# A change to a kernel

A Trainium2 kernel in raw Bass. Each change is traced through the code before it is run; then its result is given, and at the end why.

## The inputs

From the reference program:

~~~python
kernel_name = 'mk_macaron_d1_jaxref_r4_7d5bcb'
_drawn_inputs = setup_inputs
def setup_inputs(seed: int=0):
    np.random.seed(seed)
    _w = jnp.asarray
    def _L0_attn_setup():
        import jax, jax.numpy as jnp
        import numpy as np
        LOCAL_RADIUS = 127
        TOKENS_PER_BLOCK = 16
        NEG = -1000000000.0
        def _concat_3_blocks(x):
            p = jnp.pad(x, [(0, 0), (1, 1), (0, 0), (0, 0), (0, 0)])
            return jnp.concatenate([p[:, :-2], p[:, 1:-1], p[:, 2:]], axis=2)
        def _softmax_with_extra_logit(x, axis=-1):
            m = jnp.maximum(jax.lax.stop_gradient(x.max(axis, keepdims=True)), 0)
            unnorm = jnp.exp(x - m)
            denom = unnorm.sum(axis, keepdims=True) + jnp.exp(-m)
            return unnorm / denom
        key = jax.random.key(seed)
        ks = jax.random.split(key, 5)
        B, L, D, H, dh = (2, 1024, 256, 16, 64)
        return {'x': jax.random.normal(ks[0], (B, L, D), jnp.float32), 'Wq': jax.random.normal(ks[1], (D, H, dh), jnp.float32) * 0.02, 'Wk': jax.random.normal(ks[2], (D, H, dh), jnp.float32) * 0.02, 'Wv': jax.random.normal(ks[3], (D, H, dh), jnp.float32) * 0.02, 'Wo': jax.random.normal(ks[4], (H, dh, D), jnp.float32) * 0.02}
    _L0_attn_in = _L0_attn_setup()
    def _L0_ffn_setup():
        import jax, jax.numpy as jnp
        import numpy as np
        EPS = 1e-08
        def _ternary_linear(x, w):
            alpha = jnp.mean(jnp.abs(w))
            w_t = jnp.sign(w) * (jnp.abs(w) > 0.5 * alpha).astype(w.dtype)
            w_q = w + jax.lax.stop_gradient(w_t - w)
            d = x.shape[-1]
            rms = jnp.sqrt(jnp.sum(x * x, axis=-1, keepdims=True)) / jnp.sqrt(jnp.asarray(d, x.dtype))
            x_norm = x / (rms + EPS)
            return jnp.einsum('bsd,fd->bsf', x_norm, w_q)
        key = jax.random.key(seed)
        k1, k2, k3 = jax.random.split(key, 3)
        d_model, d_ff = (256, 1024)
        B, S = (4, 1024)
        x = jax.random.normal(k1, (B, S, d_model), dtype=jnp.float32)
        w_up = jax.random.normal(k2, (d_ff, d_model), dtype=jnp.float32) * 0.02
        w_down = jax.random.normal(k3, (d_model, d_ff), dtype=jnp.float32) * 0.02
        return {'x': x, 'w_up': w_up, 'w_down': w_down}
    _L0_ffn_in = _L0_ffn_setup()
    _d = {'L0_attn_x': _L0_attn_in['x'], 'L0_attn_Wq': _L0_attn_in['Wq'], 'L0_attn_Wk': _L0_attn_in['Wk'], 'L0_attn_Wv': _L0_attn_in['Wv'], 'L0_attn_Wo': _L0_attn_in['Wo'], 'L0_ffn_w_up': _L0_ffn_in['w_up'], 'L0_ffn_w_down': _L0_ffn_in['w_down']}
    _x0 = _d['L0_attn_x']
    _d['L0_attn_x'] = jax.random.normal(jax.random.fold_in(jax.random.key(seed), 1), (4, 2048, 256), dtype=_x0.dtype)
    del _x0
    return _d
def setup_inputs(seed=0):
    import zlib
    import numpy as np
    out = dict(_drawn_inputs(seed))
    spreads = {}
    factors = {'L0_attn_Wq': 2.959, 'L0_attn_Wk': 3.139}
    for name, (base, spread) in spreads.items():
        noise = np.random.default_rng([zlib.crc32(name.encode()), seed]).standard_normal(out[name].shape)
        drawn = base * np.exp(spread * noise) if base else spread * noise
        out[name] = jnp.asarray(drawn.astype(out[name].dtype))
    for name, factor in factors.items():
        out[name] = (out[name] * factor).astype(out[name].dtype)
    return out
~~~

## The kernel

This version passes the check below. Parts that the changes do not touch are left out, as marked.

~~~python
import concourse.bass as bass
import numpy as np
from concourse import mybir
from contextlib import ExitStack
F32 = mybir.dt.float32
# ... lines 6 to 11 stand in the diff
AX_XY = mybir.AxisListType.XY
RMAX = bass.bass_isa.ReduceOp.max
RADD = bass.bass_isa.ReduceOp.add
P = 128
# ... lines 16 to 19 left out
H, DH = 16, 64
HD = H * DH
NPAIR = H // 2
# ... lines 23 to 28 left out
GROUP = 16
GPB = P // GROUP
LN_EPS = 1e-5
RMS_EPS = 1e-8
# ... lines 33 to 38 stand in the diff
        def sb(name, shape, dt):
            return ctx.enter_context(nc.sbuf_tensor(name, shape, dt))
        self.x = sb("x_resident", [P, FRONT + NBLK + BEHIND, D], F32)
        self.w_up = sb("w_up_ternary_T", [P, KD, FF], F16)
        self.w_down = sb("w_down_ternary_T", [P, NF, D], F16)
# ... lines 44 to 50 stand in the diff
        self.qk_scale = sb("qk_scale", [P, 1], F32)
        self.neg_qk_scale = sb("neg_qk_scale", [P, 1], F32)
        self.vo_scale = sb("vo_scale", [P, 1], F32)
    def block(self, n):
        return self.x[:, FRONT + n, :] if isinstance(n, int) else self.x[:, bass.ds(n + FRONT, 1), :].rearrange("p a d -> p (a d)")
def prepare(nc, w, x_in, wq, wk, wv, wo, w_up, w_down):
    with ExitStack() as ctx:
        def sb(name, shape, dt):
            return ctx.enter_context(nc.sbuf_tensor(name, shape, dt))
        def sem(name):
            return ctx.enter_context(nc.semaphore(name))
# ... lines 62 to 64 left out
        tern_up = sb("tern_up", [P, NF, D], F16)
        tern_down = sb("tern_down", [P, KD, FF], F16)
        positive = sb("positive", [P, NF * D], F16)
# ... lines 68 to 75 left out
        turned = [ctx.enter_context(nc.psum_tensor(f"turned{i}", [P, 4, P], F16)) for i in range(2)]
        up_loaded, down_loaded, raw_loaded = sem("up_loaded"), sem("down_loaded"), [sem(f"raw_{n}_loaded") for n in "qkvo"]
        x_loaded = sem("first_x_loaded")
        pool_step, consts_ready = sem("pool_step"), sem("consts_ready")
# ... lines 80 to 100 left out
        def _(pool):
            for t in (w.ident32, w.ident16, w.mask):
# ... lines 103 to 105 left out
            for t in (w.ident32, w.ident16):
                nc.gpsimd.affine_select(out=t[:], in_=t[:], compare_op=ALU.not_equal, fill=1.0, base=0,
                                        pattern=[[-1, P]], channel_multiplier=1).then_inc(consts_ready, 1)
            nc.gpsimd.affine_select(out=w.group16[:], in_=w.group16[:], compare_op=ALU.is_ge, fill=0.0,
                                    base=0, pattern=[[-GROUP, GPB]], channel_multiplier=1).then_inc(pool_step, 1)
            pool.wait_ge(pool_step, 5)
# ... lines 112 to 122 stand in the diff
            nc.gpsimd.partition_all_reduce(wmax_all[:], wmax[:], P, RMAX).then_inc(wmax_everywhere, 1)
        @block.vector
        def _(dve):
            steps = [0]
# ... lines 127 to 144 left out
            for n, (src, dst) in enumerate(((raw_up, tern_up), (raw_down, tern_down))):
# ... lines 146 to 148 left out
                nc.vector.scalar_tensor_tensor(out=flat_out, in0=flat_in, scalar=thr[:, n:n + 1], in1=positive[:],
                                               op0=ALU.is_gt, op1=ALU.subtract).then_inc(tern_ready, 1)
# ... lines 151 to 161 left out
            step(nc.vector.scalar_tensor_tensor(out=w.qk_scale[:], in0=pow2[:, 0:1], scalar=DH ** -0.5,
                                                in1=pow2[:, 1:2], op0=ALU.mult, op1=ALU.mult))
            nc.vector.tensor_scalar(w.neg_qk_scale[:], w.qk_scale[:], -1.0, None, ALU.mult)
            nc.vector.tensor_tensor(w.vo_scale[:], pow2[:, 2:3], pow2[:, 3:4], ALU.mult)
            for n, dst in enumerate([*w.wqkv, w.wo]):
                flat = dst[:].rearrange("p s a b -> p s (a b)")
                dve.wait_ge(high_ready, n + 1)
                nc.vector.scalar_tensor_tensor(out=flat[:, LO], in0=raw[n][:], scalar=inv2[:, n:n + 1],
# ... lines 170 to 176 stand in the diff
                    pe.wait_ge(turn_copied, n - 1)
                for j in range(4):
                    m = (4 * n + j) % 16
                    if n < 4:
                        k, f = divmod(m, NF)
                        src = tern_up[:, f, k * P:(k + 1) * P]
                    else:
                        f, k = divmod(m, KD)
                        src = tern_down[:, k, f * P:(f + 1) * P]
                    last = nc.tensor.transpose(turned[n % 2][:, j, :], src, w.ident16[:])
                last.then_inc(turn_done, 1)
        @block.scalar
        def _(act):
            up = w.w_up[:].rearrange("p k f -> p (k f)")
            down = w.w_down[:].rearrange("p f d -> p (f d)")
            for n in range(8):
                act.wait_ge(turn_done, n + 1)
                dst = (up if n < 4 else down)[:, (n % 4) * 512:(n % 4 + 1) * 512]
                nc.scalar.activation(dst, turned[n % 2][:].rearrange("p a b -> p (a b)"),
                                     ACT.Copy).then_inc(turn_copied, 1)
            act.wait_ge(inv2_ready, 1)
            for n, dst in enumerate([*w.wqkv, w.wo]):
                nc.scalar.activation(dst[:, HI].rearrange("p a b -> p (a b)"), raw[n][:], ACT.Copy,
                                     scale=inv2[:, n:n + 1]).then_inc(high_ready, 1)
def ffn_phase(nc, w, x_in=None, out=None):
    first = x_in is not None
    tag = "a" if first else "c"
    with ExitStack() as ctx:
        def sb(name, shape, dt):
            return ctx.enter_context(nc.sbuf_tensor(f"{name}_{tag}", shape, dt))
        def psum(name, shape, dt=F32):
            return ctx.enter_context(nc.psum_tensor(f"{name}_{tag}", shape, dt))
        def sem(name):
            return ctx.enter_context(nc.semaphore(f"{name}_{tag}"))
# ... lines 211 to 219 left out
        xt = [[sb(f"xT{s}{b}", [P, KD, TOK], F16) for b in range(2)] for s in "hl"]
        h = sb("h", [P, NF, TOK], F32)
        hs = [[sb(f"h{s}{b}", [P, NF, TOK], F16) for b in range(2)] for s in "hl"]
# ... lines 223 to 235 left out
        xn2s = [sb(f"x_normed2{s}", [P, TB, D], F16) for s in "hl"]
# ... lines 237 to 245 left out
        turned, xhi_ready, xlo_ready = sem("turned"), sem("xhi_ready"), sem("xlo_ready")
# ... lines 247 to 253 left out
        def separate(eng):
            eng.sem_inc(passed, 1)
        block = ctx.enter_context(nc.Block())
        def tiles(eng, step):
            step(0, 0)
            step(1, 1)
            with eng.Fori(1, NTILE // 2 - 1) as pair:
                step(pair * 2, 0)
                step(pair * 2 + 1, 1)
            for t in range(NTILE - 2, NTILE + (2 if first else 1)):
                step(t, t % 2)
# ... lines 265 to 267 left out
        def _(sp):
            if first:
                src = x_in.rearrange("b (n p) d -> p (b n) d", p=P)
                def load(t, b):
                    if not known(t) or t >= PRELOADED + 2:
                        sp.wait_ge(x_loaded[b], (t - b) * 8 - 16)
                        separate(sp)
# ... lines 275 to 282 left out
            if out is not None:
                dst = out.rearrange("b (n p) d -> p (b n) d", p=P)
                with sp.Fori(0, NTILE) as t:
                    sp.wait_ge(y_added, t * TB + TB)
                    separate(sp)
# ... lines 288 to 291 left out
        def _(pool):
# ... lines 293 to 299 left out
            def h_lo(t, b, c):
# ... lines 301 to 303 left out
                f = slice(2 * c, 2 * c + 2)
                nc.gpsimd.tensor_tensor(hs[LO][b][:, f], h[:, f], hs[HI][b][:, f],
                                        ALU.subtract).then_inc(hlo_ready, 1)
            def step(t, b):
                busy = not known(t) or t < NTILE
                earlier = first and (not known(t) or t >= 2)
                if known(t) and t == 0:
                    if first:
                        pool.sem_inc(xn2lo_ready, 1)
# ... lines 313 to 324 left out
                if earlier:
                    pool.wait_ge(xn2hi_ready, t - 1)
                    pool.wait_ge(g_done, t - 1)
                    nc.gpsimd.tensor_tensor(xn2s[LO][:], xn2[:], xn2s[HI][:], ALU.subtract).then_inc(xn2lo_ready, 1)
# ... lines 329 to 331 left out
            tiles(pool, step)
        @block.vector
        def _(dve):
            count = {"base": 0, "n": 0}
            def step_of(ins):
                count["n"] += 1
                ins.then_inc(dve_step, 1)
                dve.wait_ge(dve_step, count["base"] + count["n"])
            def normalise_begin(t, b):
                if first and (not known(t) or t >= PRELOADED):
                    dve.wait_ge(x_loaded[b], (t - b) * 8)
                    separate(dve)
# ... lines 344 to 346 left out
                separate(dve)
# ... lines 348 to 354 left out
            def normalise_end(t):
# ... lines 356 to 360 left out
                if not known(t) or t >= 1:
                    dve.wait_ge(turned, t * 2)
# ... lines 363 to 365 left out
            def x_lo(t, b):
                for k in range(KD):
                    dve.wait_ge(xhi_ready, t * 2 + k + 1)
                    nc.vector.tensor_tensor(xt[LO][b][:, k], xT_ps[:, k], xt[HI][b][:, k],
# ... lines 370 to 394 left out
            def second_begin(t):
                dve.wait_ge(y_added, t * TB + TB)
                separate(dve)
# ... lines 398 to 400 left out
                separate(dve)
# ... lines 402 to 411 left out
            def g_split(t):
                dve.wait_ge(g_done, t + 2)
                at = (slice(t * TB * GPB, (t + 1) * TB * GPB) if known(t) else bass.ds(t * (TB * GPB), TB * GPB))
                step_of(nc.vector.tensor_copy(w.g[:, :, HI, at], g_ps[:]))
                nc.vector.tensor_tensor(w.g[:, :, LO, at], g_ps[:], w.g[:, :, HI, at],
                                        ALU.subtract).then_inc(g_copied, 1)
            def step(t, b):
# ... lines 419 to 422 left out
                if known(t) and t == 0:
                    if first:
                        dve.sem_inc(g_copied, 1)
# ... lines 426 to 457 left out
            with dve.Fori(1, NTILE // 2 - 1) as pair:
                count["base"], count["n"] = (pair - 1) * per_round + before, 0
# ... lines 460 to 462 left out
            count["base"], count["n"] = before + per_round * (NTILE // 2 - 2), 0
# ... lines 464 to 466 left out
        def _(pe):
            def turn(t):
                for k in range(KD):
# ... lines 470 to 475 left out
                    last.then_inc(turned, 1)
            def up(t, b, pair):
                if pair == 0:
                    pe.wait_ge(xlo_ready, t * 2 + 2)
                for f in (2 * pair, 2 * pair + 1):
# ... lines 481 to 483 left out
                    for k in range(KD):
                        for s in (HI, LO):
# ... lines 486 to 496 left out
            def down(t, b, c):
# ... lines 498 to 500 left out
                for f in range(NF):
                    if c == 0 and f % 2 == 0:
                        pe.wait_ge(hlo_ready, t * 4 + f // 2 + 1)
                    for s in (HI, LO):
# ... lines 505 to 508 left out
            def side(t):
                pe.wait_ge(xn2lo_ready, t + 2)
                pe.wait_ge(g_copied, t + 1)
                for k in range(KD):
                    for c in range(TB):
                        for s in (HI, LO):
                            last = nc.tensor.matmul(g_ps[:, k, c * GPB:(c + 1) * GPB],
                                                    xn2s[s][:, c, k * P:(k + 1) * P], w.group16[:],
                                                    start=(s == HI), stop=(s == LO))
                last.then_inc(g_done, 1)
            def step(t, b):
                if known(t) and t == 0:
                    if first:
                        pe.sem_inc(g_done, 1)
# ... lines 523 to 535 left out
            tiles(pe, step)
        @block.scalar
        def _(act):
            def x_hi(t, b):
                for k in range(KD):
                    act.wait_ge(turned, t * 2 + k + 1)
                    if not known(t) or t >= 2:
                        act.wait_ge(up_done, (t - 1) * NF)
                    nc.scalar.activation(xt[HI][b][:, k], xT_ps[:, k], ACT.Copy).then_inc(xhi_ready, 1)
            def hidden(t, b, pair):
# ... lines 546 to 550 left out
                both = slice(2 * pair, 2 * pair + 2)
# ... lines 552 to 554 left out
                nc.scalar.activation(hs[HI][b][:, both], h[:, both], ACT.Copy).then_inc(hhi_ready, 1)
# ... lines 556 to 558 left out
            def step(t, b):
                if known(t) and t == 0:
                    x_hi(0, 0)
                for pair in range(4):
# ... lines 563 to 566 left out
                    if pair == 1 and first and (not known(t) or t >= 2):
                        act.wait_ge(xn2_ready, (t - 1) * TB)
                        act.wait_ge(g_done, t - 1)
                        nc.scalar.activation(xn2s[HI][:], xn2[:], ACT.Copy).then_inc(xn2hi_ready, 1)
            tiles(act, step)
def attention_phase(nc, w):
    V1, Q0, XTR, Q1, K0, YT1, K1, OUTP, YT0, V0 = PLAIN = range(10)
    SK0, SK1, SV0, SV1 = range(10, 14)
    FIRST_ORDER = [SK1, V1, Q0, XTR, Q1, SV1, K0, YT1, K1, OUTP, YT0, V0]
    LAST_ORDER = [V1, Q0, XTR, Q1, K0, YT1, K1, OUTP, SK0, YT0, V0, SV0]
# ... lines 577 to 581 left out
    LAST_SIDE = {13: SK0, 15: SV0}
    TURNS = (XTR, YT1, YT0)
    KEYS, QUERIES, VALUES = (K0, K1, SK0, SK1), (Q0, Q1), (V0, V1, SV0, SV1)
    SECOND = (K1, Q1, V1, SK1, SV1, YT1)
    N_PIECES = {k: 1 if k in TURNS else 4 if k == OUTP else 2 for k in range(14)}
    NI = len(PLAIN)
    RING = 4
    SIDE = RING
    U = RING * H
    ROUNDS = BLK_PER_BATCH // RING
    DUPS = 4 * 16
    STATS_SLOT, NORM_SLOT = 12, 13
    TURN_LAG, PV_LAG = 2, 3
    PRE = [(XTR, 0), (K0, 0), (K1, 0), (XTR, 1), (V0, 0), (V1, 0), (K0, 1), (K1, 1), (V0, 1), (Q0, 0), (Q1, 0),
           (SV0, 0), (SK0, 0)]
    PRE_ORDER = [kind for kind, _ in PRE]
    PRE_ITEMS = len(PRE)
    PRE_KEYS = sum(kind in KEYS for kind in PRE_ORDER)
    with ExitStack() as ctx:
        def sb(name, shape, dt):
            return ctx.enter_context(nc.sbuf_tensor(name, shape, dt))
        def psum(name, shape, dt=F32):
            return ctx.enter_context(nc.psum_tensor(name, shape, dt))
        def sem(name):
            return ctx.enter_context(nc.semaphore(name))
# ... lines 607 to 610 left out
        rstd = sb("b_rstd", [P, 1], F32)
        xn = sb("b_x_normed", [P, D], F32)
        xt = [sb(f"b_xT{n}", [P, KD, 2, P], F16) for n in range(2)]
        staged = sb("staged", [P, 2, HD], F16)
# ... lines 615 to 622 stand in the diff
        extra = sb("extra_logit", [P, 2, H], F32)
        denom = sb("denominator", [P, H // 2], F32)
        rden = sb("inv_denominator", [P, H // 2], F32)
        y = [sb(f"y{n}", [P, HD // 2], F32) for n in range(2)]
        yt = sb("yT_parts", [P, 2, NPAIR, P], F16)
        score_ps = [psum(f"score_ps{n}", [P, 4 * P]) for n in range(2)]
        turn_ps = [psum(f"turn_ps{n}", [P, 4 * P]) for n in range(2)]
        y_ps = [psum(f"y_ps{n}", [P, HD // 2]) for n in range(2)]
        item_ps = [psum(f"item_ps{n}", [P, 4 * P]) for n in range(2)]
        class Events:
            def __init__(self, name, ahead=0):
                self.sem, self.ahead = sem(name), ahead
            def wait(self, eng, n):
                eng.wait_ge(self.sem, n + 1 + self.ahead)
        scores_done = Events("scores_done", 1)
        max_done = Events("max_done", 2)
        bias_done = Events("bias_done")
        exp_done = Events("exp_done", 2)
# ... lines 641 to 646 stand in the diff
        item_done = sem("item_done")
        hi_done = sem("hi_done")
        lo_done = sem("lo_done")
        var_done, rstd_done, xn_done = sem("b_var_done"), sem("b_rstd_done"), sem("b_xn_done")
        k_copied, q_copied = sem("k_copied"), sem("q_copied")
        dve_step, cleared, half_set = sem("b_dve_step"), sem("b_cleared"), sem("half_set")
# ... lines 653 to 655 left out
        def separate(eng):
            eng.sem_inc(passed, 1)
        class At:
            def __init__(self, b, i):
                self.first, self.last = (isinstance(i, int) and i == 0), (isinstance(i, int) and i == ROUNDS - 1)
                self.round = b * ROUNDS + i
                self.heads = self.round * U
                self.halves = self.round * (2 * RING)
                self.blocks = self.round * RING
                sides = b * 4 + (0 if self.first else 2)
                self.items = self.round * (NI * RING) + (sides + PRE_ITEMS)
                self.his = self.round * ((NI - 1) * RING) + (sides + PRE_ITEMS)
                self.keys = self.round * (2 * RING) + (b * 2 + (PRE_KEYS if self.first else PRE_KEYS + 1))
                self.orders = [PLAIN] * RING
                if self.first:
                    self.orders = [FIRST_ORDER] + [PLAIN] * (RING - 1)
                if self.last:
                    self.orders = [PLAIN] * (RING - 1) + [LAST_ORDER]
# ... lines 674 to 686 left out
            def place(self, j, kind):
# ... lines 688 to 695 left out
        class End(At):
            def __init__(self):
                self.first = self.last = False
                self.heads, self.halves, self.blocks = NBLK * H, NBLK * 2, NBLK
                self.items = PRE_ITEMS + 4 * BATCH + NI * NBLK
                self.his = PRE_ITEMS + 4 * BATCH + (NI - 1) * NBLK
# ... lines 702 to 706 left out
        def side_item(at, j, h):
            if at.first and j == 0:
                return FIRST_SIDE.get(h)
            if at.last and j == RING - 1:
                return LAST_SIDE.get(h)
# ... lines 712 to 715 left out
        def due(at, u):
            j, h = divmod(u, H)
            if u == 0:
                return [] if at.first else [(-1, k) for _, k in finished(at, -1, H - 1)]
            return finished(at, j, h - 1) if h else finished(at, j - 1, H - 1)
        def due_late(at, u):
            return finished(at, RING - 1, H - 1) if at.last and u == U - 1 else []
        def batches(eng, body):
            with eng.Fori(0, BATCH) as b:
                body(At(b, 0), b)
# ... lines 726 to 744 stand in the diff
        def _(sp):
            def copy_keys(slot, c):
                cols = slice(512 * c, 512 * c + 512)
                for parity in range(2):
                    for part in range(2):
                        rows, to = slice(64 * parity, 64 * parity + 64), slice(64 * part, 64 * part + 64)
                        sp.dma_start(kr[to, slot, :, parity, cols], staged[rows, :, cols]).then_inc(k_copied, 16)
            def copy_queries(which, c):
                cols = slice(512 * c, 512 * c + 512)
                for parity in range(2):
                    for part in range(2):
                        rows, to = slice(64 * parity, 64 * parity + 64), slice(64 * part, 64 * part + 64)
                        sp.dma_start(qs[to, which, parity, cols], staged[rows, part, cols]).then_inc(q_copied, 16)
            keys = queries = 0
            for index, (kind, n) in enumerate(PRE):
                if kind in KEYS:
# ... lines 761 to 763 left out
                    copy_keys(SIDE if kind == SK0 else n, int(kind in SECOND))
# ... lines 765 to 771 left out
            def keys_item(at, j, kind, slot, copied):
                sp.wait_ge(lo_done, at.item(j, kind) + 1)
                separate(sp)
                sp.wait_ge(k_copied, copied * DUPS)
                separate(sp)
                copy_keys(slot, int(kind in SECOND))
            def body(at, b):
                for j in range(RING):
                    scores_done.wait(sp, at.heads + H * j - 1)
                    separate(sp)
                    copied = at.keys_before(j)
                    for kind in at.orders[j]:
                        if kind in QUERIES:
                            c = int(kind in SECOND)
                            sp.wait_ge(lo_done, at.item(j, kind) + 1)
                            separate(sp)
                            sp.wait_ge(q_copied, ((at.blocks + j + 1) * 2 + c) * DUPS)
                            separate(sp)
                            copy_queries((j + 1) % 2, c)
                        elif kind in (K0, K1):
                            keys_item(at, j, kind, (j + 2) % RING, copied)
                            copied = copied + 1
                        elif kind in (SK0, SK1):
                            if kind == SK0:
                                scores_done.wait(sp, at.heads + H * j + H // 2 - 1)
                                separate(sp)
                            keys_item(at, j, kind, SIDE, copied)
# ... lines 799 to 803 left out
        def _(pool):
# ... lines 805 to 808 left out
                nc.gpsimd.tensor_tensor(rstd[:], var_eps[:], minus_half[:], ALU.pow).then_inc(rstd_done, 1)
            def body(at, b):
                for u in range(U):
                    j, h = divmod(u, H)
# ... lines 813 to 820 stand in the diff
            for t in (*probs, *pt, yt):
                nc.gpsimd.memset(t[:], 0.0).then_inc(cleared, 1)
            nc.gpsimd.memset(sums[:], 1.0).then_inc(cleared, 1)
            nc.gpsimd.memset(extra[:], 1.0).then_inc(cleared, 1)
            inverse_deviation(2)
            batches(pool, body)
        @block.tensor
        def _(pe):
            def parts(out, left, right, tiles, n):
                for k in tiles:
                    for m, (a, b) in enumerate(((HI, HI), (HI, LO), (LO, HI))):
                        last = nc.tensor.matmul(out, left(k, a), right(k, b), start=(k == 0 and m == 0),
                                                stop=(k == n - 1 and m == 2))
# ... lines 834 to 836 left out
            def project(kind, bank, source, pieces=(0, 1)):
                c = int(kind in SECOND)
                if kind not in VALUES:
                    wt = w.wqkv[1 if kind in KEYS else 0]
                    for r in range(4):
                        if r // 2 in pieces:
                            cols = slice((4 * c + r) * P, (4 * c + r + 1) * P)
                            last = parts(bank[:, r * P:(r + 1) * P], lambda k, s: wt[:, s, k, cols], source, range(KD), KD)
                else:
                    cols = slice(512 * c, 512 * c + 512)
                    last = parts(bank[:], source, lambda k, s: w.wqkv[2][:, s, k, cols], pieces, KD)
# ... lines 848 to 854 left out
            def turn_y(h, e):
                bank = y_ps[h]
                y_done.wait(pe, e)
# ... lines 858 to 870 left out
            def scores(at, u):
                j, h = divmod(u, H)
                pair, parity = divmod(h, 2)
                max_done.wait(pe, at.heads + u - 2)
                if h == 0:
                    pe.wait_ge(k_copied, at.keys_before(j) * DUPS)
                    pe.wait_ge(q_copied, (at.blocks + j + 1) * 2 * DUPS)
                if h == H // 2 and at.first and j == 0:
                    pe.wait_ge(k_copied, (at.keys_before(j) + 1) * DUPS)
# ... lines 880 to 889 stand in the diff
                        last = nc.tensor.matmul(out[:, t * P:(t + n) * P], q, kr[:, slot:slot + n, part, parity, cols],
                                                start=not started, stop=(not todo and part == LO),
                                                skip_group_check=True)
                        started = True
# ... lines 894 to 900 stand in the diff
            def values(at, v):
                j, h = divmod(v, H)
                if h == 0:
# ... lines 904 to 915 stand in the diff
                return lambda k, s: w.g[:, k, s, bass.ts(b, P)]
            def block_item(at, b, j, kind, pieces):
                index = at.item(j, kind)
                bank, gap = at.place(j, kind)
                if kind == XTR:
                    y_done.wait(pe, at.halves + 2 * j - 1)
# ... lines 922 to 934 left out
                elif kind in (SK0, SV0):
# ... lines 936 to 942 left out
            for index, (kind, n) in enumerate(PRE):
# ... lines 944 to 950 left out
                project(kind, pre_bank(index), side_source(0) if kind in (SK0, SV0) else block_source(n))
            def body(at, b):
                for u in range(U):
                    j, h = divmod(u, H)
                    turn_probs(at, u - TURN_LAG)
# ... lines 956 to 963 left out
                        block_item(at, b, j, XTR, (0,))
                    if side in (SK0, SV0, SV1):
                        block_item(at, b, j, side, (0, 1))
                    values(at, u - PV_LAG)
                    for kind, piece in PIECES[h]:
                        if kind in (YT0, YT1):
                            block_item(at, b, j, kind, (piece,))
            pe.wait_ge(cleared, 8)
            pe.wait_ge(y_cleared, 1)
            pe.wait_ge(lo_done, PRE_ITEMS)
            pe.sem_inc(pv_done.sem, 2)
            pe.sem_inc(scores_done.sem, 1)
            batches(pe, body)
            end = End()
            turn_probs(end, -2)
            values(end, -3)
            turn_probs(end, -1)
            values(end, -2)
            values(end, -1)
            turn_y(1, end.halves - 1)
            pe.wait_ge(lo_done, end.items)
            project_out(item_ps[0], end.items)
        def destination(kind, part, xt_parity, slot):
# ... lines 987 to 991 left out
            if kind in VALUES:
                return vr[:, slot, part, 512 * c:512 * c + 512]
# ... lines 994 to 998 left out
        def ring_slot(j, kind):
            return SIDE if kind in (SK0, SK1, SV0, SV1) else (j + (1 if kind == V1 else 2)) % RING
        @block.scalar
        def _(act):
            def high(kind, index, bank, xt_parity, slot, waits=()):
                act.wait_ge(item_done, index + 1)
                for s, n in waits:
                    act.wait_ge(s, n)
                dst, src = destination(kind, HI, xt_parity, slot), result(kind, bank)
                nc.scalar.activation(dst, src, ACT.Copy).then_inc(hi_done, 1)
# ... lines 1009 to 1016 stand in the diff
                         (SK0, 0): [(q_copied, DUPS)],
                         (SV0, 0): [(cleared, 8)]}.get((kind, n), [])
                high(kind, index, pre_bank(index), n % 2, SIDE if kind == SV0 else n, waits)
            def item(at, j, kind):
                if kind == OUTP:
                    return
                copied = at.keys_before(j) if j >= 0 else 0
                starts = at.first and j == 0
                waits = []
# ... lines 1026 to 1035 left out
                if kind == V0:
                    waits = [(pv_done.sem, at.heads + H * j + pv_done.ahead)]
                if kind == SV0:
                    waits = [(pv_done.sem, at.heads + (H * j + H // 2) + pv_done.ahead)]
                if kind == SV1:
                    waits = [(pv_done.sem, at.heads + pv_done.ahead)]
                high(kind, at.item(j, kind), at.place(j, kind)[0], j % 2, ring_slot(j, kind), waits)
            def body(at, b):
                for u in range(U):
                    j, h = divmod(u, H)
                    turned_high(at, u - TURN_LAG)
# ... lines 1047 to 1053 stand in the diff
                        eight = slice(h - 7, h + 1)
                        nc.scalar.activation(extra[:, j % 2, eight], bias[:, j % 2, eight],
                                             ACT.Exp).then_inc(extra_done.sem, 1)
                    for n, kind in due_late(at, u):
                        item(at, n, kind)
            act.sem_inc(exp_done.sem, exp_done.ahead)
            act.sem_inc(extra_done.sem, extra_done.ahead)
            batches(act, body)
            end = End()
            turned_high(end, -2)
            turned_high(end, -1)
            high(YT1, end.items, y_ps[1], 0, 0)
        @block.vector
        def _(dve):
            count = {"base": 0, "n": 0}
            def step(ins):
                count["n"] += 1
                ins.then_inc(dve_step, 1)
                dve.wait_ge(dve_step, count["base"] + count["n"])
            def low(kind, hi_index, bank, xt_parity, slot):
                dve.wait_ge(hi_done, hi_index + 1)
                dst, hi = (destination(kind, part, xt_parity, slot) for part in (LO, HI))
                src = result(kind, bank)
# ... lines 1077 to 1083 stand in the diff
                dve.wait_ge(item_done, index + 1)
                nc.vector.scalar_tensor_tensor(out=w.block(n), in0=bank[:, 0:D], scalar=w.vo_scale[:],
                                               in1=w.block(n), op0=ALU.mult, op1=ALU.add).then_inc(lo_done, 1)
            def statistics(n):
                step(nc.vector.bn_stats(stats[:], w.block(n)))
                separate(dve)
# ... lines 1090 to 1097 left out
            def normalise_y(at, v, items_before):
                j, h = divmod(v, H)
                eight = slice(h - 7, h + 1)
                extra_done.wait(dve, at.halves + 2 * j + half(v))
                step(nc.vector.tensor_tensor(denom[:], sums[:, j % 2, eight], extra[:, j % 2, eight], ALU.add))
                step(nc.vector.reciprocal(rden[:], denom[:]))
                pv_done.wait(dve, at.heads + v)
                dve.wait_ge(item_done, items_before)
                nc.vector.tensor_tensor(y[half(v)][:].rearrange("p (h e) -> p h e", h=8),
                                        y_ps[half(v)][:].rearrange("p (h e) -> p h e", h=8),
                                        rden[:].unsqueeze(2).broadcast_to([P, 8, DH]),
# ... lines 1109 to 1112 left out
            for index, (kind, n) in enumerate(PRE):
                low(kind, index, pre_bank(index), n % 2, SIDE if kind == SV0 else n)
# ... lines 1115 to 1117 left out
            def item(at, j, kind):
                if kind == OUTP:
                    add_out(at.item(j, kind), at.blocks + j - 1, at.place(j, kind)[0])
                else:
                    low(kind, at.hi(j, kind), at.place(j, kind)[0], j % 2, ring_slot(j, kind))
            before = count["n"]
            PER_ROUND = RING * (2 + 2 * 2)
            def body(at, b):
                count["base"], count["n"] = at.round * PER_ROUND + before, 0
# ... lines 1127 to 1137 stand in the diff
                    for n, kind in due(at, u):
                        item(at, n, kind)
                    if h == STATS_SLOT:
                        statistics(at.blocks + j + 3)
                    if h == NORM_SLOT:
                        normalise_x(at.blocks + j + 3, at.item(j, XTR) + 1)
                    if h in (3, 11):
                        normalise_y(at, u - 4, at.before(j))
                    for n, kind in due_late(at, u):
                        item(at, n, kind)
                assert count["n"] == PER_ROUND
            dve.wait_ge(cleared, 8)
            dve.sem_inc(max_done.sem, max_done.ahead)
            dve.sem_inc(ptlo_done.sem, 2)
            dve.sem_inc(y_done.sem, 1)
            batches(dve, body)
            end = End()
            count["base"], count["n"] = before + PER_ROUND * BATCH * ROUNDS, 0
            turned_low(end, -2)
            turned_low(end, -1)
            normalise_y(end, -1, end.items)
            low(YT1, end.his, y_ps[1], 0, 0)
            add_out(end.items + 1, NBLK - 1, item_ps[0])
# ... lines 1161 to 1183 left out
~~~

## The check

Each version is built for the chip and then run in the instruction-level simulator with its race detector on. The run must end, and the outputs must be finite and agree with the reference within bounds. A version can fail by a data race, a semaphore race, a deadlock, NaN or inf, wrong values, a read of memory that it has not written, or a refusal by the build. The simulator fills memory that was never written with NaN and refuses most reads of bytes that still belong to an earlier tile.

## Change 1, to the kernel above

~~~diff
--- before.py
+++ after.py
@@ -6,6 +6,7 @@
 F16 = mybir.dt.float16
 BF16 = mybir.dt.bfloat16
 I32 = mybir.dt.int32
+U16 = mybir.dt.uint16
 ALU = mybir.AluOpType
 ACT = mybir.ActivationFunctionType
 AX_X = mybir.AxisListType.X
@@ -33,6 +34,7 @@
 NEG = -1.0e30
 FRONT, BEHIND = 1, 3
 HI, LO = 0, 1
+INNER, FIRST, LAST = 0, 1, 2
 PRELOADED = 2
 class Persistent:
     def __init__(self, nc, ctx):
@@ -44,7 +46,7 @@
         self.wqkv = [sb(f"w{n}_split", [P, 2, KD, HD], F16) for n in "qkv"]
         self.wo = sb("wo_split", [P, 2, NPAIR, D], F16)
         self.g = sb("side_sums_T", [P, KD, 2, (BATCH + 1) * P], F16)
-        self.mask = sb("mask", [P, 4 * P], BF16)
+        self.mask = sb("mask", [P, 3, 3 * P], BF16)
         self.ident32 = sb("ident32", [P, P], F32)
         self.ident16 = sb("ident16", [P, P], F16)
         self.group16 = sb("group_one_hot", [P, GPB], F16)
@@ -112,11 +114,10 @@
             nc.gpsimd.affine_select(out=w.group16[:], in_=w.group16[:], compare_op=ALU.is_ge, fill=0.0,
                                     base=GROUP - 1, pattern=[[GROUP, GPB]],
                                     channel_multiplier=-1).then_inc(consts_ready, 1)
-            left, right = w.mask[:, 0:P], w.mask[:, 3 * P:4 * P]
-            nc.gpsimd.affine_select(out=left, in_=left, compare_op=ALU.is_gt, fill=NEG,
-                                    base=0, pattern=[[1, P]], channel_multiplier=-1).then_inc(consts_ready, 1)
-            nc.gpsimd.affine_select(out=right, in_=right, compare_op=ALU.is_gt, fill=NEG,
-                                    base=0, pattern=[[-1, P]], channel_multiplier=1).then_inc(consts_ready, 1)
+            for place, compare, sign in ((INNER, ALU.not_equal, 1), (FIRST, ALU.is_gt, 1), (LAST, ALU.is_gt, -1)):
+                outer = w.mask[:, place, 0:P]
+                nc.gpsimd.affine_select(out=outer, in_=outer, compare_op=compare, fill=NEG, base=0,
+                                        pattern=[[-sign, P]], channel_multiplier=sign).then_inc(consts_ready, 1)
             pool.wait_ge(absum_ready, 2)
             nc.gpsimd.partition_all_reduce(absum_all[:], absum[:], P, RADD).then_inc(absum_everywhere, 1)
             pool.wait_ge(wmax_ready, 4)
@@ -170,7 +171,7 @@
                                                in1=flat[:, HI], op0=ALU.mult, op1=ALU.subtract)
         @block.tensor
         def _(pe):
-            pe.wait_ge(consts_ready, 5)
+            pe.wait_ge(consts_ready, 6)
             for n in range(8):
                 pe.wait_ge(tern_ready, 1 + n // 4)
                 if n >= 2:
@@ -615,8 +616,8 @@
         qs = sb("q_stacked", [P, 2, 2, HD], F16)
         kr = sb("k_twice", [P, RING + 1, 2, 2, HD], F16)
         vr = sb("v_parts", [P, RING + 1, 2, HD], F16)
-        probs = [sb(f"probs{n}", [P, 4 * P], F32) for n in range(2)]
-        pt = [sb(f"probsT{n}", [P, 2, 4 * P], F16) for n in range(2)]
+        probs = [sb(f"probs{n}", [P, 3 * P], F32) for n in range(2)]
+        pt = [sb(f"probsT{n}", [P, 2, 5 * P], F16) for n in range(2)]
         score_max = sb("score_max", [P, 2, H], F32)
         bias = sb("exp_bias", [P, 2, H], F32)
         sums = sb("prob_sums", [P, 2, H], F32)
@@ -641,6 +642,8 @@
         turned = Events("b_turned", TURN_LAG)
         pthi_done = Events("pthi_done", TURN_LAG)
         ptlo_done = Events("ptlo_done", TURN_LAG + 2)
+        merged = Events("merged")
+        parted = Events("parted", TURN_LAG + 1)
         pv_done = Events("pv_done", PV_LAG + 2)
         extra_done = Events("extra_done", 1)
         y_done = Events("y_done", 2)
@@ -726,19 +729,27 @@
                 with eng.Fori(1, ROUNDS - 1) as i:
                     body(At(b, i), b)
                 body(At(b, ROUNDS - 1), b)
-        LEFT, MIDDLE, OWN, RIGHT = range(4)
-        def tiles(at, v):
+        OUTER, MIDDLE, OWN, LEFT, RIGHT = range(5)
+        BEYOND = 3
+        merged_cols = slice(0, 3 * P)
+        def place_of(at, v):
             j = v // H
             if at.first and j == 0:
-                return range(MIDDLE, RIGHT + 1)
+                return FIRST
             if (at.last and j == RING - 1) or (at.first and j < 0) or isinstance(at, End):
-                return range(LEFT, OWN + 1)
-            return range(LEFT, RIGHT + 1)
-        def columns(at, v):
-            t = tiles(at, v)
-            return slice(t[0] * P, (t[-1] + 1) * P)
-        def slot_of_tile(j, t):
-            return {LEFT: (j - 1) % RING, MIDDLE: SIDE, OWN: j % RING, RIGHT: (j + 1) % RING}[t]
+                return LAST
+            return INNER
+        def score_tiles(at, v):
+            j, place = v // H, place_of(at, v)
+            left, right = (j - 1) % RING, (j + 1) % RING
+            tiles = [(OUTER, right if place == FIRST else left), (MIDDLE, SIDE), (OWN, j % RING)]
+            return tiles + ([(BEYOND, right)] if place == INNER else [])
+        def value_tiles(at, v):
+            j, place = v // H, place_of(at, v)
+            left, right = (j - 1) % RING, (j + 1) % RING
+            inner = [(MIDDLE, SIDE), (OWN, j % RING)]
+            return inner + ([(LEFT, left), (RIGHT, right)] if place == INNER
+                            else [(OUTER, right if place == FIRST else left)])
         def half(v):
             return (v % H) // (H // 2)
         @block.sync
@@ -813,8 +824,21 @@
                     max_done.wait(pool, at.heads + u)
                     nc.gpsimd.tensor_tensor(bias[:, j % 2, h:h + 1], score_max[:, j % 2, h:h + 1],
                                             w.neg_qk_scale[:], ALU.mult).then_inc(bias_done.sem, 1)
+                    part_outer(at, u - TURN_LAG)
                     if h == STATS_SLOT:
                         inverse_deviation(at.blocks + j + 3)
+            def part_outer(at, v):
+                if place_of(at, v) != INNER:
+                    pool.sem_inc(parted.sem, 1)
+                    return
+                ptlo_done.wait(pool, at.heads + v)
+                pv_done.wait(pool, at.heads + v - 2)
+                for t, sign in ((LEFT, 1), (RIGHT, -1)):
+                    last = nc.gpsimd.affine_select(out=pt[v % 2][:, :, t * P:(t + 1) * P], in_=pt[v % 2][:, :, 0:P],
+                                                   compare_op=ALU.is_gt, fill=0.0, base=0,
+                                                   pattern=[[0, 2], [-sign, P]], channel_multiplier=sign)
+                last.then_inc(parted.sem, 1)
+            pool.sem_inc(parted.sem, 1)
             inverse_deviation(0)
             nc.gpsimd.memset(vr[:, 2:], 0.0).then_inc(cleared, 1)
             inverse_deviation(1)
@@ -880,10 +904,10 @@
                 out = score_ps[u % 2]
                 cols = slice(pair * P, (pair + 1) * P)
                 q = qs[:, j % 2, parity, cols]
-                todo, started = list(tiles(at, u)), False
+                todo, started = score_tiles(at, u), False
                 while todo:
-                    t, slot, n = todo[0], slot_of_tile(j, todo[0]), 1
-                    while n < len(todo) and slot_of_tile(j, todo[n]) == slot + n:
+                    (t, slot), n = todo[0], 1
+                    while n < len(todo) and todo[n][1] == slot + n:
                         n += 1
                     todo = todo[n:]
                     for part in (HI, LO):
@@ -894,7 +918,7 @@
                 last.then_inc(scores_done.sem, 1)
             def turn_probs(at, v):
                 exp_done.wait(pe, at.heads + v)
-                for t in tiles(at, v):
+                for t in (OUTER, MIDDLE, OWN):
                     last = nc.tensor.transpose(turn_ps[v % 2][:, t * P:(t + 1) * P],
                                                probs[v % 2][:, t * P:(t + 1) * P], w.ident32[:])
                 last.then_inc(turned.sem, 1)
@@ -904,12 +928,12 @@
                     pe.wait_ge(lo_done, at.item(j, V1) + 1)
                 if h == H // 2:
                     pe.wait_ge(lo_done, at.item(j, YT1) + 1)
-                ptlo_done.wait(pe, at.heads + v)
+                (parted if place_of(at, v) == INNER else ptlo_done).wait(pe, at.heads + v)
                 out = y_ps[half(v)][:, (h % 8) * DH:(h % 8 + 1) * DH]
-                passes = [(t, a, b) for t in tiles(at, v) for a, b in ((HI, HI), (HI, LO), (LO, HI))]
-                for n, (t, a, b) in enumerate(passes):
+                passes = [(t, slot, a, b) for t, slot in value_tiles(at, v) for a, b in ((HI, HI), (HI, LO), (LO, HI))]
+                for n, (t, slot, a, b) in enumerate(passes):
                     last = nc.tensor.matmul(out, pt[v % 2][:, a, t * P:(t + 1) * P],
-                                            vr[:, slot_of_tile(j, t), b, h * DH:(h + 1) * DH],
+                                            vr[:, slot, b, h * DH:(h + 1) * DH],
                                             start=(n == 0), stop=(n == len(passes) - 1))
                 last.then_inc(pv_done.sem, 1)
             def side_source(b):
@@ -1009,8 +1033,7 @@
             def turned_high(at, v):
                 turned.wait(act, at.heads + v)
                 pv_done.wait(act, at.heads + v - 2)
-                cols = columns(at, v)
-                nc.scalar.activation(pt[v % 2][:, HI, cols], turn_ps[v % 2][:, cols], ACT.Copy).then_inc(pthi_done.sem, 1)
+                nc.scalar.activation(pt[v % 2][:, HI, merged_cols], turn_ps[v % 2][:, merged_cols], ACT.Copy).then_inc(pthi_done.sem, 1)
             for index, (kind, n) in enumerate(PRE):
                 waits = {(K0, 1): [(k_copied, DUPS)], (K1, 1): [(k_copied, 2 * DUPS)],
                          (Q0, 0): [(k_copied, 3 * DUPS)], (Q1, 0): [(k_copied, 4 * DUPS)],
@@ -1047,7 +1070,7 @@
                     for n, kind in due(at, u):
                         item(at, n, kind)
                     bias_done.wait(act, at.heads + u)
-                    head = probs[u % 2][:, columns(at, u)]
+                    head = probs[u % 2][:]
                     nc.scalar.activation(head, head, ACT.Exp, bias=bias[:, j % 2, h:h + 1],
                                          scale=w.qk_scale[:], accum_out=sums[:, j % 2, h:h + 1]).then_inc(exp_done.sem, 1)
                     if h % 8 == 7:
@@ -1077,7 +1100,7 @@
                 nc.vector.tensor_tensor(dst, src, hi, ALU.subtract).then_inc(lo_done, 1)
             def turned_low(at, v):
                 pthi_done.wait(dve, at.heads + v)
-                cols = columns(at, v)
+                cols = merged_cols
                 nc.vector.tensor_tensor(pt[v % 2][:, LO, cols], turn_ps[v % 2][:, cols], pt[v % 2][:, HI, cols],
                                         ALU.subtract).then_inc(ptlo_done.sem, 1)
             def add_out(index, n, bank):
@@ -1127,11 +1150,19 @@
                 for u in range(U):
                     j, h = divmod(u, H)
                     scores_done.wait(dve, at.heads + u)
+                    place = place_of(at, u)
+                    if place == INNER:
+                        separate(dve)
+                        nc.vector.copy_predicated(score_ps[u % 2][:, 0:P], w.mask[:, LAST, 0:P].bitcast(U16),
+                                                  score_ps[u % 2][:, BEYOND * P:(BEYOND + 1) * P]
+                                                  ).then_inc(merged.sem, 1)
+                    else:
+                        dve.sem_inc(merged.sem, 1)
+                    merged.wait(dve, at.heads + u)
                     turned.wait(dve, at.heads + u - 2)
                     separate(dve)
-                    cols = columns(at, u)
-                    nc.vector.tensor_tensor_reduce(out=probs[u % 2][:, cols], in0=score_ps[u % 2][:, cols],
-                                                   in1=w.mask[:, cols],
+                    nc.vector.tensor_tensor_reduce(out=probs[u % 2][:], in0=score_ps[u % 2][:, merged_cols],
+                                                   in1=w.mask[:, place, :],
                                                    scale=1.0, scalar=0.0, op0=ALU.add, op1=ALU.max,
                                                    accum_out=score_max[:, j % 2, h:h + 1]).then_inc(max_done.sem, 1)
                     turned_low(at, u - TURN_LAG)
~~~

### Trace

1. The diff, in order:
- `U16` and `INNER, FIRST, LAST` are added.
- `w.mask` becomes `[P, 3, 3 * P]` BF16, filled by three affine_selects; PE waits for `consts_ready` 6.
- `probs` shrinks to 3P columns and `pt` grows to 5P.
- Semaphores `merged` (ahead 0) and `parted` (ahead 3) are added.
- `tiles`, `columns` and `slot_of_tile` give way to `place_of`, `score_tiles` and `value_tiles`.
- Pool gains `part_outer` and one initial increment of `parted`.
- PE changes its tile lists in `scores`, `turn_probs` and `values`, and the wait in `values`.
- ACT uses columns 0:3P in `turned_high` and in the exp.
- DVE gains `copy_predicated` into `score_ps`, then a reduce over 3P columns.

2. Constants. `consts_ready` receives 2 (identities) + 1 (second group16 select) + 3 = 6, equal to the new wait. The memset loop names `w.mask`, and `pool.wait_ge(pool_step, 5)` precedes the selects; lines 103 to 105 are left out. With p the query and j the key column, FIRST keeps p-j>0 (the old right mask), LAST keeps j-p>0 (the old left mask), and INNER blocks only the diagonal. These agree with the removed lines.

3. Does the merge choose the right scores? The predicate is mask LAST as U16: zero where j>p, nonzero NEG bits where j<=p. The left score stays for j>p and BEYOND (right) replaces it for j<=p. INNER then blocks the diagonal. With radius 127, left is legal at j>p and right at j<p, so the 3P columns hold exactly the legal entries. Legality: one tensor input from PSUM (`score_ps`), one from SBUF, and a 4-byte output to PSUM. The Trainium skill's PSUM page permits one PSUM input and requires 4-byte writes; both are met. Nothing printed forbids the U16 predicate.

4. Score grouping. INNER j=0: (0,3),(1,4),(2,0),(3,1) gives two runs of two. j=3: (0,2),(1,4),(2,3),(3,0) gives four runs. FIRST: (0,1),(1,4),(2,0), all single. LAST: (0,2),(1,4),(2,3), all single. The tile index advances with the slot in each run, and 4P fp32 columns are 2 KiB, one bank. `start` is set only on the first matmul, so each later HI finds clear bits and LO adds. The values are right.

5. DVE ordering. `scores_done.wait` precedes the copy. The copy increments `merged`, and `merged.wait(dve, at.heads + u)` asks for heads+u+1, exactly one increment per head. Could the `else` increment overtake an outstanding copy? No: the previous head's wait was already met before the next `dve.sem_inc`. The next writer of the bank, `scores(u+2)`, waits for `max_done` of u, which follows the copy. Closed.

6. Probabilities. The reduce writes all 3P columns before exp reads `probs[u % 2][:]`, under `bias_done`. PE transposes tiles 0 to 2, ACT and DVE write `pt` columns 0:3P in HI and LO. The memsets of `probs` and `pt` are still counted in `cleared` 8: 1+2+2+1+1+1. `probs` loses 1024 bytes in all, `pt` gains 1024, and the mask gains 1280; the growth is small.

7. `part_outer` contents. The partition is the key k, the column the query q. LEFT keeps k-q>0 and RIGHT keeps q-k>0, matching step 3 transposed. `value_tiles` pairs LEFT with the left slot and RIGHT with the right. For j=-1 the slots are 2, 4, 3, 0, the previous round's last block. Operands are SBUF fp16, legal for Pool. Each Q7 core stays in its own partitions.

8. Counts of `parted`. One initial increment, then v=-2 and v=-1 make 3, and v=0 makes 4; `parted.wait(v)` asks for v+4. Cycle? Pool at u waits for `ptlo_done(u-2)`, which needs DVE's max(u) and ACT's `turned_high(u-2)`, neither behind Pool's `part_outer(u-2)`, and for `pv_done(u-4)`, which PE issues at u-1. No deadlock.

9. Reuse of `pt`. `turned_high(v+2)` waits for `pv_done(v)`, and for INNER, `values(v)` waits for `parted(v)`. This protects `pt[:, :, 0:P]` while Pool reads it, provided that the `parted` wait really means that the selects of v are complete.

10. Does it? The INNER branch increments with `last.then_inc(parted.sem, 1)`, at completion on the Q7 cores. The other branch does `pool.sem_inc(parted.sem, 1); return`, with no wait. The Trainium skill's PSUM page says that sequencer instructions run once earlier ones are dispatched, not complete. Take the last round of a batch: v=47 (j=2, h=15) is INNER and v=48 (j=3, h=0) is LAST. At u=49 Pool queues the two selects for 47. At u=50 it waits for `max_done(50)`, queues the bias multiply, then runs `sem_inc` for 48. For v=47 PE needs heads+51. Before the selects finish the count is heads+50, so the increment meant for 48 can lift it to heads+51.

11. Does anything on Pool force completion of the 47 selects before that increment? Its only wait between them is `max_done(50)`. That needs `scores(50)` and `turned(48)`. On PE at u=50, `turn_probs(48)` precedes `values(47)`. The `scores` call stands in lines 956 to 963, left out, but every printed line from `block_item` XTR on lacks it, so it is before `values(47)` too. At u=49 PE waited only for `parted(46)`. ACT's `turned_high(47)` waits for `pv_done(45)`; DVE's `turned_low(47)` feeds the selects and does not follow them. `normalise_y` comes at h=3, u=51. `inverse_deviation` is at h=12. No path runs from the selects of 47 to the increment of 48.

12. Other transitions: from LAST or FIRST to INNER, the sequencer increments come first and the selects later, so those are ordered. PE never waits on `parted` for LAST or FIRST heads. Only INNER to LAST is exposed, once in every batch.

13. Forecast. The arithmetic, counts and mask logic hold. The fault met first should be the wait for `parted` at v=47 of a batch's last round, which either the selects' completion or the unordered `pool.sem_inc` for v=48 can satisfy. If it is met early, a read of the LEFT and RIGHT parts of `pt` during the select follows, a data race behind the semaphore race. The multiply and the wait for `max_done(50)` may hide it in time, but do not order it, so a race detector should report it.

Verdict before the run: it fails with a semaphore race (chance of passing: 27 in 100).

### Result

The version failed with a semaphore race.

~~~text
SemaphoreRace: Pool (I-4965) increments semaphore 158:parted from 243 to 244 and is not ordered after PE (I-12134)'s wait for it >= 243, which can be met by Pool (I-4960) (incremented it to 243) and also by this update: on hardware the wait may pass after either.
~~~

## Trying a fix

Steps 10 and 11 found this fault. PE's wait for 243 is `parted` for head 239, v=47 of batch 0's last round. Pool (I-4960) completes that head's selects; Pool (I-4965), raising 243 to 244, is the bare `pool.sem_inc(parted.sem, 1)` for v=48.

~~~diff
--- before.py
+++ after.py
@@ -830,4 +830,5 @@
             def part_outer(at, v):
                 if place_of(at, v) != INNER:
+                    parted.wait(pool, at.heads + v - 1)
                     pool.sem_inc(parted.sem, 1)
                     return
~~~

For v=48 Pool now waits for 243, so its increment follows the completion that PE's wait counts, which makes it safe. The initial increment meets the first such wait, for 1 at v=-2, and each later wait asks for exactly the count already queued, across batches too. No other engine is involved, so no deadlock arises. The remaining risk is a fault in the LAST heads or a later batch that the early stop hid; the counts there agree. Chance of passing: 88 in 100.

The patched version passed the check.

The run confirms that the added wait removes the race at 243 and that no other fault shows in the check; it was not run on a chip. The patch cures the fault. It gives up an overlap: Pool cannot pass v=48 until the selects of v=47 are complete. The wait is needed only there; before the other non-INNER increments it asks for counts that sequencer increments have already reached. Guarding that one transition would also serve.

## Why change 1 failed

The deciding rule, from the Trainium skill's PSUM page, is that a bare `sem_inc` waits only for the dispatch of earlier engine instructions, so its increment does not show that they are complete unless a wait that covers them or an explicit drain comes before it.

Before the change `values` waited on `ptlo_done` for all heads. After its initial increment, that semaphore rises only when a DVE subtraction in `turned_low` completes, so no bare increment could stand in for a head.

A chip is exposed too: PE could read the LEFT and RIGHT parts of `pt` before the selects have written them. How often that would happen is not run.

The trace in hindsight. Steps 10 and 11 decided it, and both hold. Step 11 placed the `scores` call although it lies in left-out lines; the message agrees with its conclusion that nothing orders the two. Step 12's claim that the exposure is confined to INNER to LAST fits both runs: the patched version leaves the increments of the INNER branch as they were, and the check reports nothing else. The data race named in step 13 was not reported by either run.

To carry over. When one branch increments a semaphore on completion of an engine instruction and the other uses a bare `sem_inc` on the same engine, check the change from the first branch to the second. The bare increment must be ordered after the previous completion, as the added wait does, or after the wait that counts that completion; ordered after neither, it can satisfy the wait in the completion's place.
